# A change to a kernel

A Trainium2 kernel in raw Bass. Each change is traced through the code before it is run; then its result is given, and at the end why.

## The inputs

From the reference program:

~~~python
kernel_name = 'mk_conv_attn_hybrid_d2_conv_nhwc256_r2_672dbb'
~~~

The reference program's inputs, by name, type and shape:

~~~text
x: float32 [4, 32, 32, 128]
L0_conv_v_w: float32 [128, 256]
L0_conv_v_b: float32 [256]
L0_conv_qd_w: float32 [128, 144]
L0_conv_qd_b: float32 [144]
L0_conv_qs_w: float32 [128, 72]
L0_conv_qw_w: float32 [128, 72]
L0_conv_qw_b: float32 [72]
L0_conv_out_w: float32 [256, 128]
L0_conv_out_b: float32 [128]
L0_conv_prior: float32 [1, 1, 1, 1, 9, 2]
L0_conv_dscale: float32 [1, 1, 1, 8, 1, 1]
L1_attn_W_x: float32 [256, 128]
L1_attn_b_x: float32 [256]
L1_attn_W_slice: float32 [32, 32]
L1_attn_b_slice: float32 [32]
L1_attn_W_temp: float32 [1, 32]
L1_attn_b_temp: float32 [1]
L1_attn_W_out: float32 [128, 256]
L1_attn_b_out: float32 [128]
L1_ffn_Wr: float32 [128, 8]
L1_ffn_br: float32 [8]
L1_ffn_ln_g: float32 [8, 128]
L1_ffn_ln_b: float32 [8, 128]
L1_ffn_W1: float32 [8, 128, 512]
L1_ffn_b1: float32 [8, 512]
L1_ffn_W2: float32 [8, 512, 128]
L1_ffn_b2: float32 [8, 128]
~~~

## The kernel

This version passes the check below. Parts that the changes do not touch are left out, as marked.

~~~python
from contextlib import ExitStack
from collections import namedtuple
import concourse.bass as bass
from concourse import mybir
F32 = mybir.dt.float32
I32 = mybir.dt.int32
U32 = mybir.dt.uint32
ALU = mybir.AluOpType
ACT = mybir.ActivationFunctionType
AX = mybir.AxisListType.X
P = 128
B, HH, WW, C = 4, 32, 32, 128
# ... lines 13 to 15 left out
G, GC, K = 8, 32, 9
# ... lines 17 to 20 left out
GRID = 32
# ... lines 22 to 27 left out
PARTS = 2
# ... lines 29 to 39 left out
HG, S, DH = 4, 32, 32
# ... lines 41 to 51 left out
GROUP_SLOTS = PARTS * len(CHUNK_SETS)
SLOTS = G * GROUP_SLOTS
LAST = IMAGES_GROUPS * GROUP_SLOTS
ALL_CHUNKS = LAST // PARTS
PREP_SLOTS = 22
COLUMN_SLOTS = tuple(range(11, 11 + COLUMN_STEPS))
COLUMN, TURN, SCALE = 4, 30, 40
# ... lines 59 to 96 left out
x_away x_within x_ready y_away y_within y_ready a_summed a_taken a_lifted out_summed out_copied
# ... lines 98 to 125 left out
def share_of(slot, first, slots, count):
    at = slot - first
    return range(count * at // slots, count * (at + 1) // slots) if 0 <= at < slots else range(0)
def conv_attn_moe(nc, t_in, out):
    x_d = t_in["x"].rearrange("b h w c -> (b h w) c").rearrange("(b t p) c -> b p t c", t=NT, p=P)
    out_d = out.rearrange("b h w c -> (b h w) c").rearrange("(b t p) c -> b p t c", t=NT, p=P)
    with ExitStack() as ctx:
# ... lines 133 to 182 left out
        count = sb("count", [P, GRID])
        zeros = sb("zeros", [P, P])
        ones = sb("ones", [P, P])
        earlier = sb("earlier", [P, P])
# ... lines 187 to 190 left out
        vd = sb("vd", [P, 2, GRID, GC])
        ysb = sb("ysb", [P, DEPTH, CHUNK, NU, GRID])
        xsb = sb("xsb", [P, DEPTH, CHUNK, NV, GRID])
        asb = sb("asb", [P, GRID, NI, AM])
# ... lines 195 to 197 left out
        at = [0]
# ... lines 199 to 226 left out
        grid_i = early[:, 4 * G * K + 2 * pos_n:4 * G * K + 2 * pos_n + GRID].bitcast(I32)
        at[0] = 0
        tn_tok = part(NT * C).rearrange("p (t c) -> p t c", t=NT)
        tnT = part(N)
        xpT = part(2 * N).rearrange("p (h n) -> p h n", h=2)
        xp_tok = part(NT * 256).rearrange("p (t c) -> p t c", t=NT)
        eT = part(2 * N).rearrange("p (h n) -> p h n", h=2)
        e_tok = part(NT * 256).rearrange("p (t c) -> p t c", t=NT)
        temp_sb = part(512)
        rtemp = part(512)
        bdE = part(2 * P).rearrange("p (h n) -> p h n", h=2)
        Msb = part(2 * P).rearrange("p (h n) -> p h n", h=2)
        at[0] = 0
        gateT = part(N)[0:E, :]
        xn_tok = part(NT * C).rearrange("p (t c) -> p t c", t=NT)
        xtT = part(N)
        xsT = part(ROWS * P).rearrange("p (i n) -> p i n", i=ROWS)
        hT = part(2 * HID).rearrange("p (r j n) -> p r j n", r=2, j=HJ)
        row_base = part(NT * E).rearrange("p (t e) -> p t e", e=E)
        row_marks = part(TOP * NT * E).rearrange("p (c t e) -> p c t e", c=TOP, e=E)
        tile_marks = part(E * E).rearrange("p (i e) -> p i e", e=E)
        owner = part(ROWS * E).rearrange("p (i e) -> p i e", e=E)
        owner_col = part(ROWS * HJ * E).rearrange("p (i j e) -> p i j e", j=HJ, e=E)
        rows_in = region[:, REGION - ROWS * C:REGION].rearrange("p (i c) -> p i c", i=ROWS)
        rows_out = rows_in
        assert at[0] <= REGION - ROWS * C
        tail_ring = asb[:, :, :, :].rearrange("p x i n -> p (x i n)")[:, 0:(TAIL_RING - RING) * 2 * HID]\
            .rearrange("p (r w n) -> p r w n", r=TAIL_RING - RING, w=2)
        gn_stats = sb("gn_stats", [P, 2, 6])
        gn_mv = sb("gn_mv", [P, 2])
        gn_diff = sb("gn_diff", [P, 1])
        gn_mean = sb("gn_mean", [P, 1])
        gn_spread = sb("gn_spread", [P, 1])
        gn_std = sb("gn_std", [P, 1])
        gn_r = sb("gn_r", [P, 1])
        f_stats = sb("f_stats", [P, NT, 6])
        f_mv = sb("f_mv", [P, NT, 2])
        f_sd = sb("f_sd", [P, NT])
        f_r = sb("f_r", [P, NT])
        norms = sb("norms", [P, NT, 4])
        a_max = sb("a_max", [P, 2])
        a_nmax = sb("a_nmax", [P, 2])
        a_sum = sb("a_sum", [P, 2])
        a_rs = sb("a_rs", [P, 2])
        a_norm = sb("a_norm", [P, 2])
        a_rn = sb("a_rn", [P, 2])
        a_sc = sb("a_sc", [P, 2])
        gate = sb("gate", [P, NT, E])
        gate2 = sb("gate2", [P, NT, E])
        chosen = sb("chosen", [P, TOP, NT, E])
        marks = sb("marks", [P, NT + 1, E])
        tile_count = sb("tile_count", [P, E])
        first_tile = sb("first_tile", [P, E])
        row_f32 = sb("row_f32", [P, TOP * NT])
        row_no = sb("row_no", [P, TOP * NT], U32)
        reached = sb("reached", [P, ROWS, E + 1])
        owner_f = sb("owner_f", [P, ROWS])
        owner_no = sb("owner_no", [P, ROWS], I32)
        scale_col = sb("scale_col", [P, ROWS])
        shift_col = sb("shift_col", [P, ROWS])
        b1_col = sb("b1_col", [P, ROWS, HJ])
        g_w = sb("g_w", [P, TOP, NT])
        rl = sb("rl", [P, NT, E])
        top_v = sb("top_v", [P, NT, 8])
        top_i = sb("top_i", [P, NT, 8], U32)
        top_f = sb("top_f", [P, NT, 2])
        g_d = sb("g_d", [P, NT])
# ... lines 294 to 299 stand in the diff
            return ps[:, bank + t // 4, (t % 4) * P:(t % 4 + 1) * P]
        def two(bank):
            return ps[:, bank:bank + 2, :].rearrange("p a n -> p (a n)")
        def image(b):
            return x_tok[:, b * NT:(b + 1) * NT, :]
        def bank_of(b, use):
            return 6 if b < B - 1 else (6, 4, 2, 0)[use % 4]
        def hidden_bank(b, i):
            return 6 if b < B - 1 else i % 4
        def expert_bank(b, i):
            return 7 if b < B - 1 else 4 + i % 2
        def ring_of(b, i):
            size = RING if b < B - 1 else TAIL_RING
            r = i % size
            woven = (B - 1) * len(range(r, ROWS, RING)) if r < RING else 0
            return r, (b * len(range(r, ROWS, RING)) if b < B - 1 else woven) + i // size + 1
        def ring_part(r, w):
            return ring[:, r, w, :] if r < RING else tail_ring[:, r - RING, w, :]
        ring_loaded = (s.ring_0, s.ring_1, s.ring_2, s.ring_3, s.ring_4, s.ring_5, s.ring_6, s.ring_7, s.ring_8,
                       s.ring_9, s.ring_10, s.ring_11)
        tiles_loaded = (s.tiles_loaded_0, s.tiles_loaded_1, s.tiles_loaded_2)
        def prep_bank(b, c):
            return 6 if b else 6 - 2 * (c % 2)
        def turn_bank(b, h):
            return 6 if b else 6 - 2 * h
        def project_bank(ig):
            return 6 if ig < IMAGES_GROUPS - 1 else 4
        def rows_of(ig):
            return rowstage[:, ig, :, :] if ig < 2 else rw[:, ig % 2, :, :]
        def wait_rows(eng, ig):
            if ig < 2:
                eng.wait_ge(s.rows_copied, 1)
            else:
                eng.wait_ge(rows_loaded[ig % 2], 16 * (ig // 2))
        def chunk_of(ch):
            cc = ch % len(CHUNK_SETS)
            return ch // len(CHUNK_SETS), CHUNK_FIRST[cc], CHUNK_SETS[cc]
        def wait_taken(eng, slots):
            eng.wait_ge(s.a_taken, slots - LIFTED[slots])
            if LIFTED[slots]:
                eng.wait_ge(s.a_lifted, LIFTED[slots])
        def first_column(n):
            at = n % GROUP_SLOTS
            return NV * sum(sum(PAIRS, ())[:at]), NV * PAIRS[at // PARTS][at % PARTS]
        def own_wait(eng):
            eng.sem_inc(s.own_wait, 1)
        block = ctx.enter_context(nc.Block())
        loads = {"conv": 0, "rest": 0}
        @block.sync
        def _(sp):
            def load(dst, src, which="rest"):
                loads[which] += 1
                sp.dma_start(dst, src).then_inc(s.weights_loaded if which == "rest" else s.conv_weights_loaded, 16)
            def bc(ap, n, rows=P):
                return ap.rearrange("(o n) -> o n", o=1).broadcast_to([rows, n])
            def load_conv_weights():
                nk = G * K
                load(wd_raw, t_in["L0_conv_qd_w"], "conv")
                load(wq[:, 2 * nk:3 * nk], t_in["L0_conv_qs_w"], "conv")
                load(wq[:, 3 * nk:4 * nk], t_in["L0_conv_qw_w"], "conv")
                load(wv[:, :], t_in["L0_conv_v_w"], "conv")
                load(bd_raw, bc(t_in["L0_conv_qd_b"], 2 * nk), "conv")
                load(prior_b[:, :, :].rearrange("p k d -> p (k d)"),
                     bc(t_in["L0_conv_prior"].rearrange("a b c d k x -> (a b c d k x)"), 2 * K), "conv")
                load(dscale_b[:, :], bc(t_in["L0_conv_dscale"].rearrange("a b c g k x -> (a b c g k x)"), G), "conv")
                load(qbias[:, 3 * nk:4 * nk], bc(t_in["L0_conv_qw_b"], nk), "conv")
                load(outb_b[:, :], bc(t_in["L0_conv_out_b"], C), "conv")
# ... lines 367 to 371 left out
            def load_other_weights():
                load(wx_raw, t_in["L1_attn_W_x"].rearrange("(h p) c -> p h c", p=P))
                load(wout_raw, t_in["L1_attn_W_out"])
                for h in range(HG):
                    load(ws_raw[h * S:(h + 1) * S, :].rearrange("p (j d) -> p j d", j=HG),
                         t_in["L1_attn_W_slice"].rearrange("g (o d) -> g o d", o=1).broadcast_to([S, HG, DH]))
# ... lines 378 to 392 left out
                sp.dma_start(sorted_dram.rearrange("(i p) c -> p i c", p=P),
                             zeros[:, :].rearrange("p (o c) -> p o c", o=1).broadcast_to([P, ROWS, C]))\
# ... lines 395 to 414 left out
            def load_values(ig):
# ... lines 416 to 420 left out
                for j in range(4):
                    sp.dma_start(vd[j * GRID:(j + 1) * GRID, ig % 2, :, :].rearrange("p x c -> p (x c)"),
                                 values_dram[b][g].rearrange("(y x) c -> y (x c)", x=GRID))\
# ... lines 424 to 499 left out
        def _(pl):
# ... lines 501 to 520 left out
            pl.iota(grid_i, pattern=[[1, GRID]], base=0, channel_multiplier=0).then_inc(s.constants_made, 1)
# ... lines 522 to 572 left out
            def y_distances(ch):
                ig, first, sets = chunk_of(ch)
                if first == 0:
                    wait_rows(pl, ig)
                if ch >= DEPTH:
                    pl.wait_ge(s.a_summed, PARTS * (ch - DEPTH + 1))
                pl.tensor_tensor(ysb[:, ch % DEPTH, 0:sets, NU - 1, :],
                                 rows_of(ig)[:, 1, first:first + sets].rearrange("p (s o) -> p s o", o=1)
                                 .broadcast_to([P, sets, GRID]),
                                 count[:, :].rearrange("p (o q) -> p o q", o=1).broadcast_to([P, sets, GRID]),
                                 ALU.subtract).then_inc(s.y_away, 1)
            def weigh(ch):
                ig, first, sets = chunk_of(ch)
                pl.wait_ge(s.y_within, ch + 1)
                for u in range(NU):
                    pl.tensor_tensor(ysb[:, ch % DEPTH, 0:sets, u, :], ysb[:, ch % DEPTH, 0:sets, NU - 1, :],
                                     rows_of(ig)[:, 2 + u, first:first + sets].rearrange("p (s o) -> p s o", o=1)
                                     .broadcast_to([P, sets, GRID]), ALU.mult).then_inc(s.y_ready, 1)
# ... lines 591 to 596 left out
            for n in range(LAST):
                ch, part_no = n // PARTS, n % PARTS
                if part_no == 0:
                    if ch + 3 < ALL_CHUNKS:
                        y_distances(ch + 3)
                    if ch + 2 < ALL_CHUNKS:
# ... lines 603 to 607 left out
        def _(pe):
            later_steps = [later for slot in range(SLOTS) for later in prep_steps(PE_PREP, slot)]
            def prepare(b, step):
# ... lines 611 to 629 left out
                elif step < TURN:
# ... lines 631 to 642 left out
                    bank = prep_bank(b, c)
                    if c < NT:
                        query(bank, c)
                        if c == 0:
                            pe.wait_ge(s.differenced, 2 * b + 2)
                        pe.matmul(ps[:, bank + 1, 0:G * GC], xdiff[:, c * P:(c + 1) * P], wv[:, :],
                                  start=True, stop=True).then_inc(s.columns_summed, 1)
                    else:
                        query(bank, NT + 2 * (c - NT))
                        query(bank + 1, NT + 2 * (c - NT) + 1).then_inc(s.columns_summed, 1)
# ... lines 653 to 662 left out
            def query(bank, t):
                first = 256 * (t // NV) + t % NV
                return pe.matmul(ps[0:SETS, bank, 0:COLS],
# ... lines 666 to 678 left out
            def products(n):
                ch, at = n // PARTS, n % GROUP_SLOTS
                bank = PRODUCT_BANK[at]
                pairs = PAIRS[at // PARTS][n % PARTS]
                before = sum(PAIRS[at // PARTS][:n % PARTS])
                for q in range(pairs):
                    for j in range(NJ):
                        col = (before + q) * NJ + j
                        for i in range(NI):
                            rows = slice(HALF_ROWS * i, HALF_ROWS * i + HALF_ROWS)
                            last = pe.matmul(ps[64 * j:64 * j + 64, bank + i, NV * GRID * q:NV * GRID * (q + 1)],
# ... lines 690 to 693 left out
                last.then_inc(s.a_summed, 1)
            def contract(ig):
                pe.wait_ge(values_loaded[ig % 2], 16 * 4 * (ig // 2 + 1))
                wait_taken(pe, GROUP_SLOTS * (ig + 1))
                xs = GRID // 4
# ... lines 699 to 775 left out
            def attend(b, step):
# ... lines 777 to 816 left out
                elif step[:-1] == "logits":
# ... lines 818 to 828 left out
                    bank = bank_of(b, 6 + i)
                    pe.matmul(ps[:, bank, :], ws_bd[:, :], xpT[:, h, c * 512:(c + 1) * 512], start=True, stop=True)
                    pe.matmul(ps[:, bank + 1, :], head_pick[32 * i:32 * i + 32, :], rtemp[32 * i:32 * i + 32, :],
# ... lines 832 to 875 left out
                elif step == "ranks":
                    pe.wait_ge(s.gate_done, b + 1)
                    pe.wait_ge(s.sort_consts, 6)
                    bank = bank_of(b, 16)
                    pe.matmul(ps[:, bank, 0:(NT + 1) * E], earlier[:, :], marks[:, :, :].rearrange("p t e -> p (t e)"),
                              start=True, stop=False, skip_group_check=True)
                    for t in range(NT):
                        last = pe.matmul(ps[:, bank, (t + 1) * E:(NT + 1) * E].rearrange("p (t e) -> p t e", e=E),
                                         ones[:, :], marks[:, t:t + 1, :].broadcast_to([P, NT - t, E]),
                                         start=False, stop=(t == NT - 1), skip_group_check=True)
                    last.then_inc(s.ranks_summed, 1)
                elif step == "turn_gate":
                    if woven:
                        pe.wait_ge(s.slots_ready, b + 1)
                    bank = bank_of(b, 18)
                    for t in range(NT):
                        last = pe.transpose(ps[0:E, bank + t // 4, (t % 4) * P:(t % 4 + 1) * P], gate[:, t, :],
# ... lines 893 to 959 left out
            for n in range(LAST):
                ig, at = n // GROUP_SLOTS, n % GROUP_SLOTS
                b, g, slot, ch = ig // G, ig % G, n % SLOTS, n // PARTS
# ... lines 963 to 970 left out
                if n % PARTS == 0:
# ... lines 972 to 997 left out
        def _(act):
            act.wait_ge(s.small_constants, 1)
            def prepare(b, step):
# ... lines 1001 to 1022 left out
                else:
                    h, bank = step - TURN, turn_bank(b, step - TURN)
# ... lines 1025 to 1030 left out
                    act.activation(rowstage[:, 2 * h:2 * h + 2, :, :].rearrange("p g r n -> p g (r n)"),
                                   ps[:, bank:bank + 2, 0:KINDS * SETS], ACT.Copy).then_inc(s.rows_copied, 1)
# ... lines 1033 to 1046 left out
            def x_ramp(ch, v):
                act.wait_ge(s.x_within, ch + 1)
                sets = chunk_of(ch)[2]
                act.activation(xsb[:, ch % DEPTH, 0:sets, v, :], xsb[:, ch % DEPTH, 0:sets, NV - 1, :], ACT.Relu,
# ... lines 1051 to 1061 left out
            def lift(n):
                bank = PRODUCT_BANK[n % GROUP_SLOTS]
                first, m = first_column(n)
                act.wait_ge(s.a_summed, n + 1)
                act.activation(asb[:, :, :, first:first + m].rearrange("p x i m -> p i x m"),
                               ps[:, bank:bank + 2, 0:GRID * m].rearrange("p i (m x) -> p i x m", x=GRID),
                               ACT.Copy).then_inc(s.a_lifted, 1)
            def attend(b, step):
# ... lines 1070 to 1112 left out
                elif step == "gateT":
                    bank = bank_of(b, 18)
                    act.wait_ge(s.gate_turned, b + 1)
                    act.activation(gateT, ps[0:E, bank:bank + 2, :].rearrange("p a n -> p (a n)"), ACT.Copy)\
                       .then_inc(s.gateT_copied, 1)
            def soften(b, h):
                act.wait_ge(s.max_done, 2 * b + h + 1)
                act.activation(eT[:, h, :], eT[:, h, :], ACT.Exp, bias=a_nmax[:, h:h + 1],
                               accum_out=a_sum[:, h:h + 1]).then_inc(s.exp_done, 1)
            def gelu(b, i):
                act.wait_ge(s.hidden_summed, ROWS * b + i + 1)
                act.wait_ge(s.columns_ready, b + 1)
                if i >= 2:
                    act.wait_ge(s.expert_summed, ROWS * b + i - 1)
                for j in range(HJ):
                    last = act.activation(hT[:, i % 2, j, :], ps[:, hidden_bank(b, i), j * P:(j + 1) * P], ACT.Gelu,
                                          bias=b1_col[:, i, j:j + 1])
                last.then_inc(s.hidden_ready, 1)
            def work(b, slot):
                for step in ACT_STEPS.get(slot, ()):
                    attend(b, step)
                for i in tile_of(slot):
                    if i < ROWS:
                        gelu(b, i)
            def side(b, slot):
                if b == 0:
                    for image_no, step in prep_steps(ACT_PREP, slot):
                        prepare(image_no, step)
                    if slot == TURN_SLOT:
                        turn_weights()
                for b_, at in works(b, slot):
                    work(b_, at)
            for _, step in ACT_PREP:
                if step < TURN + 2 or step == SCALE:
                    prepare(0, step)
            act.wait_ge(s.small_constants, 7)
            for ch in range(2):
                x_edges(ch)
                for v in range(NV):
                    x_ramp(ch, v)
                prepare(0, TURN + 2 + ch)
            for n in range(LAST):
                ch, part_no = n // PARTS, n % PARTS
                side(n // SLOTS, n % SLOTS)
                if ch + 2 < ALL_CHUNKS:
                    if part_no == 0:
                        x_edges(ch + 2)
                        x_ramp(ch + 2, 0)
                    else:
                        x_ramp(ch + 2, 1)
                        x_ramp(ch + 2, 2)
                if lifted(n):
                    lift(n)
                if n % GROUP_SLOTS == 0 and n:
                    spread_out(n // GROUP_SLOTS - 1)
            spread_out(IMAGES_GROUPS - 1)
            for slot in range(LAST_SLOT + 1):
                side(B, slot)
        @block.vector
        def _(dve):
            def chain(sem, ins, value):
                ins.then_inc(sem, 1)
                dve.wait_ge(sem, value)
            def along(a, n):
                return a.rearrange("p (m o) -> p m o", o=1).broadcast_to([P, a.shape[1], n])
            def across(a, n):
                return a.rearrange("p (o m) -> p o m", o=1).broadcast_to([P, n, a.shape[1]])
            def small_constants():
# ... lines 1181 to 1186 stand in the diff
                chain(s.small_constants, dve.tensor_scalar(pos_i[:, 1, :], pos_i[:, 1, :], 5, None,
                                                           ALU.logical_shift_right), 3)
                dve.tensor_copy(row_f[:, :], row_i[:, 1:2])
                chain(s.small_constants, dve.tensor_copy(pos[:, :, :], pos_i), 4)
                dve.tensor_scalar(pos[:, :, :], pos[:, :, :], 1.0, None, ALU.add)
                for a in range(1, NA):
                    last = dve.tensor_scalar(past[:, a - 1:a], row_f[:, :], float(a * K), None, ALU.is_ge)
                chain(s.small_constants, last, 5)
                chain(s.small_constants, dve.tensor_tensor(lane[:, :], past[:, 0:NA - 2], past[:, 1:NA - 1],
                                                           ALU.subtract), 6)
                dve.tensor_tensor(pick[:, 1:2], lane[:, 0:1], lane[:, 3:4], ALU.add)
                dve.tensor_tensor(pick[:, 2:3], lane[:, 1:2], past[:, 4:5], ALU.add)
                dve.scalar_tensor_tensor(pick[:, 0:1], lane[:, 2:3], 1.0, past[:, 0:1], ALU.add, ALU.subtract)\
                   .then_inc(s.small_constants, 1)
            def sort_constants():
                dve.wait_ge(s.small_constants, 2)
                dve.tensor_scalar(full_tiles[:, :], count[:, 0:E], float(P), None, ALU.mult)
                dve.tensor_tensor(before_e[:, :, :], along(count[:, 0:E], E), across(count[:, 0:E], E), ALU.is_gt)
            def conv_constants():
                nk = G * K
                dve.wait_ge(s.conv_weights_loaded, 16 * loads["conv"])
                dve.tensor_copy(wq[:, 0:2 * nk].rearrange("p (d m) -> p d m", d=2),
                                wd_raw.rearrange("p (m d) -> p d m", d=2)).then_inc(s.conv_consts, 1)
                for d in range(2):
                    last = dve.tensor_tensor(
                        qbias[:, d * nk:(d + 1) * nk].rearrange("p (g k) -> p g k", g=G),
                        bd_raw.rearrange("p (g k d) -> p d g k", g=G, d=2)[:, d, :, :],
                        prior_b[:, :, d].rearrange("p (o k) -> p o k", o=1).broadcast_to([P, G, K]), ALU.add)
                last.then_inc(s.conv_consts, 1)
                chain(s.conv_consts, dve.tensor_copy(
                    qbias[:, 2 * nk:3 * nk].rearrange("p (g k) -> p g k", g=G),
                    dscale_b[:, :].rearrange("p (g o) -> p g o", o=1).broadcast_to([P, G, K])), 3)
            def prepare(b, step):
                if step == 1:
                    dve.wait_ge(s.x_copied, b + 1)
                    own_wait(dve)
                    for c in range(2):
                        last = dve.bn_stats(gn_stats[:, c, :], xnorm[:, c * 512:(c + 1) * 512])
                    chain(s.gn_chain, last, 4 * b + 1)
                    own_wait(dve)
                    dve.bn_aggr(gn_mv[:, :], gn_stats[:, :, :].rearrange("p a s -> p (a s)"))\
                       .then_inc(s.channel_stats, 1)
                elif step == 2:
                    dve.wait_ge(s.group_mean, b + 1)
                    dve.tensor_copy(gn_mean[:, :], ps[:, 6, 0:1]).then_inc(s.gn_chain, 1)
                    dve.wait_ge(s.channel_stats, b + 1)
                    chain(s.gn_chain, dve.tensor_tensor(gn_diff[:, :], gn_mv[:, 0:1], ps[:, 6, 0:1], ALU.subtract),
                          4 * b + 3)
                    dve.scalar_tensor_tensor(gn_spread[:, :], gn_diff[:, :], gn_diff[:, :], gn_mv[:, 1:2],
                                             ALU.mult, ALU.add).then_inc(s.spread, 1)
                elif step == 3:
                    dve.wait_ge(s.group_std, b + 1)
                    chain(s.gn_chain, dve.reciprocal(gn_r[:, :], gn_std[:, :]), 4 * b + 4)
                    chain(s.normalised, dve.tensor_scalar(xnorm, xnorm, gn_mean[:, :], gn_r[:, :],
                                                          ALU.subtract, ALU.mult), b + 1)
                elif step == 20:
                    dve.tensor_copy(row_diff[:, 0:WW], xnorm[:, 0:WW])
                    chain(s.differenced, dve.tensor_tensor(row_diff[:, WW:N], xnorm[:, WW:N], xnorm[:, 0:N - WW],
                                                           ALU.subtract), 2 * b + 1)
                elif step == 15:
                    rd = row_diff.rearrange("p (y x) -> p y x", x=WW)
                    xd = xdiff.rearrange("p (y x) -> p y x", x=WW)
                    dve.tensor_copy(xd[:, :, 0:1], rd[:, :, 0:1])
                    dve.tensor_tensor(xd[:, :, 1:WW], rd[:, :, 1:WW], rd[:, :, 0:WW - 1], ALU.subtract)\
                       .then_inc(s.differenced, 1)
                elif step == 16:
                    dve.tensor_tensor(image(b), image(b), outb_b[:, :].rearrange("p (o c) -> p o c", o=1)
                                      .broadcast_to([P, NT, C]), ALU.add).then_inc(s.out_bias_added, 1)
                elif step < COLUMN + COLUMN_STEPS:
                    c = step - COLUMN
                    if c == 0:
                        dve.wait_ge(s.differenced, 2 * b + 2)
                        if b:
                            dve.wait_ge(s.values_stored, 16 * G * b)
                    bank = prep_bank(b, c)
                    dve.wait_ge(s.columns_summed, COLUMN_STEPS * b + c + 1)
                    if c < NT:
                        columns = take_query(bank, c)
                    else:
                        take_query(bank, NT + 2 * (c - NT))
                        columns = take_query(bank + 1, NT + 2 * (c - NT) + 1)
                    if c == 0:
                        columns = dve.tensor_tensor(v_sb[:, c, :], ps[:, bank + 1, 0:G * GC], vbias[:, :], ALU.add)
                    columns.then_inc(s.columns_biased, 1)
                elif step in (SCALE, 21, 22):
                    find_places(b, step)
                else:
                    edge_weights(b, (19, 23).index(step))
            def take_query(bank, t):
                return dve.tensor_tensor(q_all[:, :, :, t // NA, t % NA, :],
                                         ps[0:SETS, bank, 0:COLS].rearrange("p (q g k) -> p q g k", q=4, g=G),
                                         qbias[0:SETS, :].rearrange("p (q g k) -> p q g k", q=4, g=G), ALU.add)
            part_of = lambda q: q_all[:, q, :, :, :, :].rearrange("p g i a k -> p g i (a k)")
            def find_places(b, step):
                if step == SCALE:
                    q2 = q_flat[:, 0:2 * QN].rearrange("p (d n) -> p d n", d=2)
                    sig = q_flat[:, 2 * QN:3 * QN]
                    dve.wait_ge(s.sigmoid_done, b + 1)
                    chain(s.position_chain, dve.scalar_tensor_tensor(
                        q2, q2, MAX_SCALE, sig.rearrange("p (o n) -> p o n", o=1).broadcast_to([SETS, 2, QN]),
                        ALU.mult, ALU.mult), 3 * b + 1)
                elif step == 21:
                    for d in range(2):
                        v = q_flat[:, d * QN:(d + 1) * QN].rearrange("p (g m) -> p g m", g=G)
                        last = dve.tensor_tensor(v, v, pos[0:SETS, d, :].rearrange("p (o m) -> p o m", o=1)
                                                 .broadcast_to([SETS, G, SET_TILES * K]), ALU.add)
                    chain(s.position_chain, last, 3 * b + 2)
                else:
                    if b == 0:
                        dve.wait_ge(s.constants_made, TURN_CLEAR)
                    else:
                        dve.wait_ge(s.rows_turned, TURN_STEPS * b)
                    for d in range(2):
                        last = dve.tensor_scalar(turn_in[0:SETS, :, d, :, 0:AK], part_of(d), -1.0, float(WW),
                                                 ALU.max, ALU.min)
                    chain(s.position_chain, last, 3 * b + 3)
            def edge_weights(b, d):
                w = q_flat[:, 3 * QN:4 * QN]
                if d == 0:
                    dve.wait_ge(s.edges_taken, b + 1)
                    chain(s.edge_chain, dve.scalar_tensor_tensor(w, q_flat[:, 0:QN], 1.0, w, ALU.min, ALU.mult), b + 1)
                    return
                for u in range(NU):
                    half = slice(u * NV * K, (u + 1) * NV * K)
                    for i in range(NI):
                        last = dve.scalar_tensor_tensor(
                            turn_in[0:SETS, :, 2 + u, i, half],
                            part_of(1)[:, :, i, half], 1.0, part_of(3)[:, :, i, half], ALU.min, ALU.mult)
                last.then_inc(s.weights_ready, 1)
            def turn_weights():
                dve.wait_ge(s.ln_cols_copied, 4)
                dve.tensor_tensor(ws_bd[:, :], ws_bd[:, :], head_mask[:, :], ALU.mult)
                dve.wait_ge(s.weights_loaded, 16 * loads["rest"])
                dve.tensor_scalar(wt_bd[:, :], head_mask[:, :], wt_col[:, :], None, ALU.mult)
                dve.tensor_scalar(bslice_col[:, :], bslice_raw[:, :], -LOG_NEG_LOG_EPS, None, ALU.add)\
                   .then_inc(s.setup_done, 1)
            def x_distances(ch):
                ig, first, sets = chunk_of(ch)
                if first == 0:
                    wait_rows(dve, ig)
                if ch >= DEPTH:
                    dve.wait_ge(s.a_summed, PARTS * (ch - DEPTH + 1))
# ... lines 1329 to 1341 stand in the diff
                dve.wait_ge(s.a_summed, n + 1)
                if n % GROUP_SLOTS == 0 and n:
                    dve.wait_ge(s.out_summed, n // GROUP_SLOTS)
                dve.tensor_copy(asb[:, :, :, first:first + m].rearrange("p x i m -> p i x m"),
                                ps[:, bank:bank + 2, 0:GRID * m].rearrange("p i (m x) -> p i x m", x=GRID))\
                   .then_inc(s.a_taken, 1)
            def conv_add(ig):
                b = ig // G
                dve.wait_ge(s.projected, ig + 1)
                dve.wait_ge(s.conv_added, ig)
                dve.wait_ge(s.out_bias_added, B if b else 1)
                dve.tensor_tensor(image(b), image(b), two(project_bank(ig)).rearrange("p (t c) -> p t c", t=NT), ALU.add)\
                   .then_inc(s.conv_added, 1)
            def attend(b, step):
                img = image(b)
                one = lambda t: x_tok[:, b * NT + t, :]
                if step == "stats":
                    dve.wait_ge(s.conv_added, G * (b + 1))
                    own_wait(dve)
                    for t in range(NT):
                        last = dve.bn_stats(f_stats[:, t, :], one(t))
                    chain(s.ln_chain, last, b + 1)
                    own_wait(dve)
                    for t in range(NT):
                        last = dve.bn_aggr(f_mv[:, t, :], f_stats[:, t, :])
                    last.then_inc(s.ln_stats, 1)
                elif step == "normalise":
                    dve.wait_ge(s.values_stored, 16 * G * B)
                    dve.wait_ge(s.rows_stored, 16 * B)
                    dve.wait_ge(s.ln_std, b + 1)
                    chain(s.ln_recip, dve.reciprocal(f_r[:, :], f_sd[:, :]), b + 1)
                    for t in range(NT):
                        last = dve.tensor_scalar(tn_tok[:, t, :], one(t), f_mv[:, t, 0:1], f_r[:, t:t + 1],
                                                 ALU.subtract, ALU.mult)
                    last.then_inc(s.tile_normalised, 1)
                elif step == "bout":
                    dve.wait_ge(s.tile_normalised, b + 1)
                    dve.tensor_tensor(img, img, boutb_b[:, :].rearrange("p (o c) -> p o c", o=1)
                                      .broadcast_to([P, NT, C]), ALU.add).then_inc(s.bout_added, 1)
                elif step == "temps":
                    dve.wait_ge(s.temps_summed, b + 1)
                    if b:
                        dve.wait_ge(s.expert_stored, 16 * 3 * b)
                    chain(s.scale_chain, dve.tensor_scalar(temp_sb, ps[:, bank_of(b, 3), :], btemp_col[:, :], -0.4,
                                                           ALU.add, ALU.max), 2 * b + 1)
                    chain(s.scale_chain, dve.tensor_scalar(temp_sb, temp_sb, 0.4, 0.5, ALU.min, ALU.add), 2 * b + 2)
                elif step == "recip0":
                    dve.reciprocal(rtemp[:, 0:256], temp_sb[:, 0:256])
                elif step == "recip1":
                    dve.reciprocal(rtemp[:, 256:512], temp_sb[:, 256:512]).then_inc(s.rtemp_ready, 1)
                elif step in ("xp0", "xp1"):
                    half = int(step[-1])
                    dve.wait_ge(s.xp_summed, 2 * b + half + 1)
                    dve.tensor_tensor(xp_tok[:, 4 * half:4 * half + 4, :],
                                      two(bank_of(b, 4 + half)).rearrange("p (t c) -> p t c", t=4),
                                      bx_b[:, :].rearrange("p (o c) -> p o c", o=1).broadcast_to([P, 4, 256]),
                                      ALU.add).then_inc(s.xp_copied, 1)
                elif step[:-1] == "logits":
                    i = int(step[-1])
                    h, c = i // 2, i % 2
                    dve.wait_ge(s.logits_biased, 4 * b + i + 1)
                    half = eT[:, h, c * 512:(c + 1) * 512]
                    dve.tensor_tensor(half, half, ps[:, bank_of(b, 6 + i) + 1, :], ALU.mult).then_inc(s.logits_done, 1)
                elif step in ("max0", "max1"):
                    h = int(step[-1])
                    dve.wait_ge(s.logits_done, 4 * b + 2 * h + 2)
                    chain(s.max_chain, dve.tensor_reduce(a_max[:, h:h + 1], eT[:, h, :], AX, ALU.max), 2 * b + h + 1)
# ... lines 1409 to 1418 left out
                elif step == "bdE":
                    dve.wait_ge(s.slice_sums, b + 1)
                    dve.tensor_tensor(bdE, ps[:, bank_of(b, 12), 0:256].rearrange("p (h n) -> p h n", h=2),
                                      head_mask[:, :].rearrange("p (o n) -> p o n", o=1).broadcast_to([P, 2, P]),
# ... lines 1423 to 1474 left out
            def find_top(b):
                RC = 2 * NT + 2
                dve.wait_ge(s.router_summed, b + 1)
                chain(s.router_chain, dve.tensor_tensor(
                    rl[:, :, :], ps[:, bank_of(b, 17), 0:NT * E].rearrange("p (t e) -> p t e", e=E),
                    br_b[:, :].rearrange("p (o e) -> p o e", o=1).broadcast_to([P, NT, E]), ALU.add), RC * b + 1)
# ... lines 1481 to 1491 left out
            def find_gates(b):
# ... lines 1493 to 1498 left out
                for c in range(TOP):
                    last = dve.tensor_tensor(chosen[:, c, :, :], across(count[:, 0:E], NT),
# ... lines 1501 to 1507 left out
            def find_rows(b):
# ... lines 1509 to 1520 left out
                chain(s.rank_chain, dve.tensor_tensor(
                    row_marks, chosen[:, :, :, :],
                    row_base.rearrange("p (o t) e -> p o t e", o=1).broadcast_to([P, TOP, NT, E]),
# ... lines 1524 to 1529 left out
                chain(s.rank_chain, dve.tensor_tensor(reached[:, :, 0:E], along(count[:, 0:ROWS], E),
                                                      across(first_tile[:, :], ROWS), ALU.is_ge), RC * b + 8)
                chain(s.rank_chain, dve.tensor_reduce(owner_f[:, :], reached[:, :, 0:E], AX, ALU.add), RC * b + 9)
                dve.tensor_scalar(owner_no[:, :], owner_f[:, :], -1.0, None, ALU.add).then_inc(s.tiles_ready, 1)
            def find_columns(b, step):
                CC = 5
                if step == 0:
                    chain(s.own_chain, dve.tensor_tensor(owner, reached[:, :, 0:E], reached[:, :, 1:E + 1],
                                                         ALU.subtract), CC * b + 1)
                    one = owner_col[:, :, 0, :]
                    chain(s.own_chain, dve.tensor_tensor(one, owner, across(lngT[:, :], ROWS), ALU.mult),
                          CC * b + 2)
                    dve.tensor_reduce(scale_col[:, :], one, AX, ALU.add)
                    two_ = owner_col[:, :, 1, :]
                    chain(s.own_chain, dve.tensor_tensor(two_, owner, across(lnbT[:, :], ROWS), ALU.mult),
                          CC * b + 3)
                    chain(s.own_chain, dve.tensor_reduce(shift_col[:, :], two_, AX, ALU.add), CC * b + 4)
                elif step == 1:
                    for j in range(HJ):
                        last = dve.tensor_tensor(owner_col[:, :, j, :], owner,
                                                 across(b1_turned[:, :].rearrange("p (e j) -> p e j", j=HJ)[:, :, j],
                                                        ROWS), ALU.mult)
                    chain(s.own_chain, last, CC * b + 5)
                else:
                    dve.tensor_reduce(b1_col[:, :, :].rearrange("p i j -> p (i j)"), owner_col
                                      .rearrange("p i j e -> p (i j) e"), AX, ALU.add).then_inc(s.columns_ready, 1)
            def scale_rows(b, q):
                if q == 0:
                    dve.wait_ge(s.columns_ready, b + 1)
                dve.wait_ge(s.tiles_turned, TURNS * b + q + 1)
                for i in range(4 * q, min(4 * q + 4, ROWS)):
                    last = dve.tensor_scalar(xsT[:, i, :], ps[:, 6 + q % 2, i % 4 * P:(i % 4 + 1) * P],
                                             scale_col[:, i:i + 1], shift_col[:, i:i + 1], ALU.mult, ALU.add)
                last.then_inc(s.tiles_scaled, 1)
            def copy_rows(b, i):
                dve.wait_ge(s.expert_summed, ROWS * b + i + 1)
                dve.tensor_copy(rows_out[:, i, :], ps[:, expert_bank(b, i), 0:C]).then_inc(s.expert_copied, 1)
            def add_rows(b, m):
                c, t = m // NT, m % NT
                if m == 0:
                    dve.wait_ge(s.rows_picked, 16 * TOP * NT * (b + 1))
                    dve.wait_ge(s.b2_added, b + 1)
                if c:
                    dve.wait_ge(s.rows_added, TOP * NT * b + t + 1)
                x1 = x_tok[:, b * NT + t, :]
                dve.scalar_tensor_tensor(x1, picked[:, m, :], g_w[:, c, t:t + 1], x1, ALU.mult, ALU.add)\
                   .then_inc(s.rows_added, 1)
            def work(b, slot):
                for step in DVE_STEPS.get(slot, ()):
                    attend(b, step)
                for q in turn_of(slot):
                    scale_rows(b, q)
                for i in tile_of(slot):
                    if i:
                        copy_rows(b, i - 1)
                for m in share_of(slot, ADD_SLOT, ADD_SLOTS, TOP * NT):
                    add_rows(b, m)
            def side(b, slot):
                if b == 0:
                    for image_no, step in prep_steps(DVE_PREP, slot):
                        prepare(image_no, step)
                    if slot == TURN_SLOT:
                        turn_weights()
                for b_, at in works(b, slot):
                    work(b_, at)
            small_constants()
            for _, step in DVE_PREP:
                prepare(0, step)
                if step == 15:
                    conv_constants()
            x_distances(0)
            y_ramp(0)
            x_distances(1)
            y_ramp(1)
            x_distances(2)
            sort_constants()
            for n in range(LAST):
                ig, at, ch = n // GROUP_SLOTS, n % GROUP_SLOTS, n // PARTS
                if n % PARTS == 0:
                    if ch + 3 < ALL_CHUNKS:
                        x_distances(ch + 3)
                    if ch + 2 < ALL_CHUNKS:
                        y_ramp(ch + 2)
                side(ig // G, n % SLOTS)
                if at == 0 and ig >= 2 and (ig - 1) % G:
                    conv_add(ig - 2)
                elif at == 2 and ig and ig % G == 0:
                    conv_add(ig - 1)
                if not lifted(n):
                    take(n)
            conv_add(IMAGES_GROUPS - 2)
            conv_add(IMAGES_GROUPS - 1)
            for slot in range(LAST_SLOT + 1):
                side(B, slot)
def kernel(**inputs):
    import numpy as _np
    import concourse.bacc as _bacc
    from concourse import mybir as _mybir
    from concourse.bass_utils import run_bass_kernel_spmd as _run
    nc = _bacc.Bacc("TRN2", target_bir_lowering=False, num_devices=1)
    arrays, aps = {}, {}
    for name, value in inputs.items():
        a = _np.ascontiguousarray(value)
        arrays[f"in_{name}"] = a
        aps[name] = nc.dram_tensor(f"in_{name}", a.shape, _mybir.dt.from_np(a.dtype), kind="ExternalInput").ap()
    shape = arrays["in_x"].shape
    out = nc.dram_tensor("out_0", shape, _mybir.dt.float32, kind="ExternalOutput").ap()
    conv_attn_moe(nc, aps, out)
    r = _run(nc, [arrays], core_ids=[0])
    return r.results[0]["out_0"]
~~~

## The check

Each version is built for the chip and then run in the instruction-level simulator with its race detector on. The run must end, and the outputs must be finite and agree with the reference within bounds. A version can fail by a data race, a semaphore race, a deadlock, NaN or inf, wrong values, a read of memory that it has not written, or a refusal by the build. The simulator fills memory that was never written with NaN and refuses most reads of bytes that still belong to an earlier tile. The race detector takes semaphore waits and drains, with what follows from them, as order. Queue order serves between TensorE's matmuls and transposes, except in the row-tile case below; on another engine it does not order a compute instruction's write after an earlier compute instruction's read, whatever the distance. It also counts as data races, when nothing orders them, two engines on one PSUM bank and 32-partition quadrant, reads included; two matmuls from different row tiles of one tiling mode into one bank and quadrant; and two Pool instructions in which different Q7 cores both read or both write the same 16 partitions, the cores being counted from each operand's start partition. A wait on an engine's compute instruction covers its earlier compute instructions. Most reads of SBUF or PSUM bytes last written under another tensor's name are refused, padding included.

## Change 1, to the kernel above

~~~diff
--- before.py
+++ after.py
@@ -294,6 +294,7 @@
         g_e = sb("g_e", [P, NT])
         g_den = sb("g_den", [P, NT])
         ps = ctx.enter_context(nc.psum_tensor("ps", [P, 8, 512], F32))
+        grid_ps, unit_ps = ps[:, 4, 512 - GRID:512], ps[:, 5, 512 - GRID:512]
         PRODUCT_BANK = (4, 0, 2, 4, 0, 2, 4, 0, 2, 0)
         POSITIONS_MADE, EARLY_CLEAR, TURN_CLEAR, EDGE_CLEAR, ALL_MADE = 9, 10, 13, 14, 22
         def pcol(bank, t):
@@ -1181,6 +1182,8 @@
                 dve.memset(width_col[:, :], float(WW + 1))
                 dve.memset(eps_col[:, :], EPS).then_inc(s.small_constants, 1)
                 dve.wait_ge(s.constants_made, POSITIONS_MADE)
+                dve.memset(unit_ps, 1.0)
+                dve.tensor_copy(grid_ps, grid_i)
                 dve.tensor_copy(count[:, :], grid_i).then_inc(s.small_constants, 1)
                 dve.tensor_scalar(row_i[:, 1:2], row_i[:, 0:1], HALF_ROWS - 1, None, ALU.bitwise_and)
                 dve.tensor_scalar(pos_i[:, 0, :], pos_i[:, 0, :], WW - 1, None, ALU.bitwise_and)
@@ -1329,13 +1332,14 @@
                 dve.tensor_tensor(xsb[:, ch % DEPTH, 0:sets, NV - 1, :],
                                   rows_of(ig)[:, 0, first:first + sets].rearrange("p (s o) -> p s o", o=1)
                                   .broadcast_to([P, sets, GRID]),
-                                  count[:, :].rearrange("p (o q) -> p o q", o=1).broadcast_to([P, sets, GRID]),
+                                  grid_ps.rearrange("p (o q) -> p o q", o=1).broadcast_to([P, sets, GRID]),
                                   ALU.subtract).then_inc(s.x_away, 1)
             def y_ramp(ch):
                 sets = chunk_of(ch)[2]
                 dve.wait_ge(s.y_away, ch + 1)
                 v = ysb[:, ch % DEPTH, 0:sets, NU - 1, :]
-                dve.tensor_scalar(v, v, 0.0, 1.0, ALU.max, ALU.min).then_inc(s.y_within, 1)
+                dve.scalar_tensor_tensor(v, v, 0.0, unit_ps.rearrange("p (o q) -> p o q", o=1)
+                                         .broadcast_to([P, sets, GRID]), ALU.max, ALU.min).then_inc(s.y_within, 1)
             def take(n):
                 bank = PRODUCT_BANK[n % GROUP_SLOTS]
                 first, m = first_column(n)
~~~

### Trace

1. Hunks in order.
 - Hunk 1 names two views of `ps`: `grid_ps`, bank 4 columns 480..511, and `unit_ps`, bank 5 columns 480..511, on all 128 partitions.
 - Hunk 2 adds to `small_constants` a memset of `unit_ps` to 1.0 and a copy of `grid_i` into `grid_ps`, before the existing increment of `small_constants`.
 - Hunk 3 makes `x_distances` read `grid_ps` instead of SBUF `count`, and `y_ramp` read `unit_ps` as tensor operand instead of the immediate 1.0. No semaphore, wait or SBUF shape changes.

2. Are the operands legal? VectorE may write PSUM in 4-byte dtypes; both writes are fp32 at offset 480*4 = 1920 bytes in a 2048-byte bank. In `x_distances` the inputs are `rows_of(ig)` (SBUF) and `grid_ps` (PSUM); in `y_ramp` they are `v` (SBUF) and `unit_ps` (PSUM). That is one PSUM tensor each, within the VectorE limit the Trainium skill gives in "PSUM — Partial Sum Buffer". Shapes are [P, sets, 32] throughout. This closes cleanly.

3. Is the arithmetic kept? `count` was `tensor_copy(count, grid_i)`, and `grid_ps` is the same int-to-fp32 copy after `dve.wait_ge(s.constants_made, POSITIONS_MADE)`, the wait that also guards the retained read of `grid_i`. `min(max(v,0),1)` is unchanged with a tensor of ones. First reads of both views come after waits later in the DVE stream: `small_constants` is chained to 3, 4 and beyond, and a wait on a later DVE instruction covers the earlier writes. Values are right at first.

4. Do matmuls overwrite the constants? `products` writes `NV * GRID * q:NV * GRID * (q + 1)` in `bank + i`. `x_ramp(…, 0)`, `1`, `2` with `range(NV)` give NV = 3, so each pair takes 96 columns; five pairs end at 480, just below the views, and six would not fit in 512. Product bytes are disjoint from the constants. A `start=True` matmul clears bits, not data, and VectorE reads ignore those bits. For b < B-1 attention uses bank 6 or 7; the tail's full-width use of bank 4 and 5 comes through `bank_of(B - 1, …)` and through `project_bank` for the last group. `works` is left out, but that use does not decide the matter below.

5. Is bank sharing ordered? PRODUCT_BANK = (4, 0, 2, 4, 0, 2, 4, 0, 2, 0), so products at group slots 0, 3 and 6 write banks 4 and 5, partitions `64 * j:64 * j + 64`, all quadrants. DVE now reads bank 4 in every `x_distances` and bank 5 in every `y_ramp`. The same page says disjoint columns of one bank and quadrant still collide.

6. First trip, n = 0. Before the loop DVE issues `x_distances(0..2)` and `y_ramp(0..1)`. At n = 0 it issues `x_distances(3)` (bank 4) and `y_ramp(2)` (bank 5), then `take(0)`, which waits `a_summed >= 1`, if slot 0 is not lifted. PE's `products(0)` consumes chunk 0: ramps in `xsb[0]` and `ysb[0]`. ACT makes chunk 0 from `x_within`, Pool from `wait_ge(s.y_within, ch + 1)` = 1. These need DVE's work on chunk 0 only. `x_distances(3)` waits at most for `a_summed >= PARTS * (3 - DEPTH + 1)`, which must leave n = 0 runnable; with DEPTH = 4 the wait is 0. Could something make PE wait for `x_away` of chunk 3? ACT's `x_edges(2)` is the furthest it issues at n = 0, and the data for products(0) predates it. PE's waits before `products(0)` are partly left out, but their data need is chunk 0.

7. Middle trip, n = 6 (ch = 3, slot 6, bank 4). DVE issues `x_distances(6)` and `y_ramp(5)`. The first waits for `a_summed >= 2 * (7 - DEPTH)`, 6 with DEPTH = 4, meaning products 0..5 are finished; products(6) may then be in progress. PE's bank-free condition is `wait_taken` on the take or lift of slot 3 in the same bank, issued on DVE before `x_distances(6)` or performed by ACT, so it does not cover this read. Nothing afterwards orders the read before products(6), nor products(6) before it. Next groups repeat this at slots 0, 3 and 6.

8. Last trips: for ch + 3 >= ALL_CHUNKS `x_distances` stops, yet earlier groups already hold the overlap. A second pair exists against ACT: `lift(n)` reads `ps[:, bank:bank + 2, …]`, and for any lifted slot in bank 4 it is a second engine on a bank DVE reads; which slots are lifted is left out. For b = 0, `prep_bank` and `turn_bank` also give bank 4, with ACT reading banks 4 and 5 in the turn copies.

9. Weighing. Legality, initial values and column ranges hold. No wait was added to keep TensorE out of banks 4 and 5 during `x_distances` and `y_ramp`, whose whole purpose is to run ahead of the products. A PSUM bank conflict between DVE reads and PE writes is expected in the first group. Overwritten constants would matter only afterwards. The forecast is a race report on PSUM banks.

Verdict before the run: it fails with a data race (chance of passing: 3 in 100).

### Result

The version failed with a data race.

~~~text
PsumBankConflict: PSUM bank conflict (core 0): DVE READ(ps) and the earlier PE WRITE(ps) both use PSUM bank 4, partitions 0-31, and nothing orders them: the earlier instruction is PE instruction #42 and engine DVE is only synchronized with PE instructions through #38.
Prior Instruction I-3288 :  PE Matmult out=[dt.float32@ps_set+2306:[[4096, 128], [1, 86]]] in=[dt.float32@ident_set:[[128, 86], [1, 86]], dt.float32@region_set+8968:[[11776, 86], [1, 128]]] start_tensor_calc=True stop_tensor_calc=True is_transpose=True tile_size=(128, 128) tile_position=(0, 0) 
Current Instruction I-19484 : DVE TensorTensor wait:S[rows_copied]>=1 out=[dt.float32@xsb_set+64:[[6912, 128], [96, 18], [1, 32]]] in=[dt.float32@ring_set:[[4096, 128], [1, 18], [0, 32]], dt.float32@ps_set+2528:[[4096, 128], [0, 18], [1, 32]]] op=AluOpType.subtract  update:S[x_away]++1
~~~

## Why change 1 failed

Another version passed the same check. Against the failing version:

~~~diff
--- before.py
+++ after.py
@@ -294,7 +294,10 @@
         g_e = sb("g_e", [P, NT])
         g_den = sb("g_den", [P, NT])
         ps = ctx.enter_context(nc.psum_tensor("ps", [P, 8, 512], F32))
-        grid_ps, unit_ps = ps[:, 4, 512 - GRID:512], ps[:, 5, 512 - GRID:512]
+        def grid_of(bank):
+            return ps[:, bank, 512 - GRID:512]
+        def units_of(bank):
+            return ps[:, bank + 1, 512 - GRID:512]
         PRODUCT_BANK = (4, 0, 2, 4, 0, 2, 4, 0, 2, 0)
         POSITIONS_MADE, EARLY_CLEAR, TURN_CLEAR, EDGE_CLEAR, ALL_MADE = 9, 10, 13, 14, 22
         def pcol(bank, t):
@@ -1182,8 +1185,9 @@
                 dve.memset(width_col[:, :], float(WW + 1))
                 dve.memset(eps_col[:, :], EPS).then_inc(s.small_constants, 1)
                 dve.wait_ge(s.constants_made, POSITIONS_MADE)
-                dve.memset(unit_ps, 1.0)
-                dve.tensor_copy(grid_ps, grid_i)
+                for bank in sorted(set(PRODUCT_BANK)):
+                    dve.tensor_copy(grid_of(bank), grid_i)
+                    dve.memset(units_of(bank), 1.0)
                 dve.tensor_copy(count[:, :], grid_i).then_inc(s.small_constants, 1)
                 dve.tensor_scalar(row_i[:, 1:2], row_i[:, 0:1], HALF_ROWS - 1, None, ALU.bitwise_and)
                 dve.tensor_scalar(pos_i[:, 0, :], pos_i[:, 0, :], WW - 1, None, ALU.bitwise_and)
@@ -1323,7 +1327,7 @@
                 dve.tensor_scalar(wt_bd[:, :], head_mask[:, :], wt_col[:, :], None, ALU.mult)
                 dve.tensor_scalar(bslice_col[:, :], bslice_raw[:, :], -LOG_NEG_LOG_EPS, None, ALU.add)\
                    .then_inc(s.setup_done, 1)
-            def x_distances(ch):
+            def x_distances(ch, grid):
                 ig, first, sets = chunk_of(ch)
                 if first == 0:
                     wait_rows(dve, ig)
@@ -1332,14 +1336,17 @@
                 dve.tensor_tensor(xsb[:, ch % DEPTH, 0:sets, NV - 1, :],
                                   rows_of(ig)[:, 0, first:first + sets].rearrange("p (s o) -> p s o", o=1)
                                   .broadcast_to([P, sets, GRID]),
-                                  grid_ps.rearrange("p (o q) -> p o q", o=1).broadcast_to([P, sets, GRID]),
+                                  grid.rearrange("p (o q) -> p o q", o=1).broadcast_to([P, sets, GRID]),
                                   ALU.subtract).then_inc(s.x_away, 1)
-            def y_ramp(ch):
+            def y_ramp(ch, units=None):
                 sets = chunk_of(ch)[2]
                 dve.wait_ge(s.y_away, ch + 1)
                 v = ysb[:, ch % DEPTH, 0:sets, NU - 1, :]
-                dve.scalar_tensor_tensor(v, v, 0.0, unit_ps.rearrange("p (o q) -> p o q", o=1)
-                                         .broadcast_to([P, sets, GRID]), ALU.max, ALU.min).then_inc(s.y_within, 1)
+                if units is None:
+                    dve.tensor_scalar(v, v, 0.0, 1.0, ALU.max, ALU.min).then_inc(s.y_within, 1)
+                else:
+                    dve.scalar_tensor_tensor(v, v, 0.0, units.rearrange("p (o q) -> p o q", o=1)
+                                             .broadcast_to([P, sets, GRID]), ALU.max, ALU.min).then_inc(s.y_within, 1)
             def take(n):
                 bank = PRODUCT_BANK[n % GROUP_SLOTS]
                 first, m = first_column(n)
@@ -1601,24 +1608,25 @@
                 prepare(0, step)
                 if step == 15:
                     conv_constants()
-            x_distances(0)
+            x_distances(0, count[:, :])
             y_ramp(0)
-            x_distances(1)
+            x_distances(1, count[:, :])
             y_ramp(1)
-            x_distances(2)
+            x_distances(2, count[:, :])
             sort_constants()
             for n in range(LAST):
                 ig, at, ch = n // GROUP_SLOTS, n % GROUP_SLOTS, n // PARTS
-                if n % PARTS == 0:
-                    if ch + 3 < ALL_CHUNKS:
-                        x_distances(ch + 3)
-                    if ch + 2 < ALL_CHUNKS:
-                        y_ramp(ch + 2)
                 side(ig // G, n % SLOTS)
                 if at == 0 and ig >= 2 and (ig - 1) % G:
                     conv_add(ig - 2)
                 elif at == 2 and ig and ig % G == 0:
                     conv_add(ig - 1)
+                if n % PARTS == 0 and ch + 2 < ALL_CHUNKS:
+                    dve.wait_ge(s.a_summed, n + 1)
+                    bank = PRODUCT_BANK[at]
+                    if ch + 3 < ALL_CHUNKS:
+                        x_distances(ch + 3, grid_of(bank))
+                    y_ramp(ch + 2, units_of(bank))
                 if not lifted(n):
                     take(n)
             conv_add(IMAGES_GROUPS - 2)
~~~

The deciding rule comes from the check and the PSUM page: two engines may not touch one bank and quadrant unordered, even at disjoint columns.

`x_distances` now reads `grid_ps`, bank 4. Operand `ps_set+2528` is 4*512 + 480. `S[rows_copied]>=1` marks a group of `ig < 2`, and `xsb_set+64` fits chunk 0, in the calls before the main loop. That wait covers only the first ACT row copy. `turn_bank(0, 1)` is 6 - 2 = 4, and PE #42 writes a transpose at `ps_set+2306`, 4*512 + 3*86: likely the fourth block of the second turn. DVE knows PE only through #38, likely the end of the first turn. The transpose's columns end at 344, so no constant is overwritten. The original kernel read `count` from SBUF, so the same call and wait were enough.

The repair gives `count[:, :]` to the three early `x_distances` calls and the immediate to the early `y_ramp` calls. In the loop it waits `a_summed, n + 1` and reads the bank just summed, before `take(n)` frees it. Where `lifted(n)` holds, that rests on left-out lines. This cures the race.

A chip could be harmed too: overlapping accesses raise `PSUM_COLLISION`, and colliding reads mostly return wrong data. Whether they overlap on a given run is timing, not run.

The trace in hindsight. The race on bank 4 was reached, but through a different pair from the one reported. Steps 5 and 7 decided it, with `x_distances(6)` against `products(6)`; that pair is not run, though its numbers recount: slots 0, 3, 6 and a wait of 6. The message's strides, 6912 and 96, fit DEPTH = 4 if CHUNK is 18.

Step 9's "expected in the first group" holds only loosely: the reported read is for chunk 0 of group 0, but it comes before the loop and against a setup transpose, not against the products that the step had in mind. Step 6 listed those calls without testing their bank against the turns. Step 8 named `turn_bank` and bank 4 but followed only ACT's reads.

Step 4's five-pair limit follows from its own arithmetic, since six pairs of 96 columns pass 512; step 8's lifted slots rested on left-out lines, as it said. The passing version orders the step 7 pair with its `a_summed` wait.

To carry over. When a constant moves from SBUF into spare columns of a shared PSUM bank, list every engine's use of that bank, setup transposes included, and find the wait that orders each against every read, calls before the main loop first.
